# A change to a kernel

A Trainium2 kernel in raw Bass. Each change is traced through the code before it is run; then its result is given, and at the end why.

## The inputs

The reference program's inputs, by name, type and shape:

~~~text
x: float32 [8, 256, 128]
cond_1024: float32 [8, 128]
mask_Bx1x1xS_ff0: float32 [8, 1, 1, 256]
L0_cond_router_W: float32 [256, 8]
L0_cond_router_bias: float32 [8]
L0_cond_w1: float32 [128, 256]
L0_cond_w3: float32 [128, 256]
L0_cond_w2: float32 [256, 128]
L0_cond_W1e: float32 [8, 128, 128]
L0_cond_W2e: float32 [8, 128, 128]
L1_cond_W_router: float32 [8, 256]
L1_cond_router_bias: float32 [8]
L1_cond_s_w1: float32 [2, 256, 128]
L1_cond_s_w3: float32 [2, 256, 128]
L1_cond_s_w2: float32 [2, 128, 256]
L1_cond_r_w1: float32 [8, 128, 128]
L1_cond_r_w2: float32 [8, 128, 128]
L2_cond_W: float32 [128, 256]
L2_cond_b: float32 [128]
L2_cond_alpha: float32 [128]
L3_cond_c_attn_w: float32 [128, 384]
L3_cond_c_attn_b: float32 [384]
L3_cond_c_proj_w: float32 [128, 128]
L3_cond_c_proj_b: float32 [128]
L3_cond_uk_w: float32 [128, 128]
L3_cond_uk_b: float32 [128]
L3_cond_uv_w: float32 [128, 128]
L3_cond_uv_b: float32 [128]
~~~

## The kernel

This version passes the check below. Parts that the changes do not touch are left out, as marked.

~~~python
from contextlib import ExitStack
import numpy as np
import concourse.bass as bass
from concourse import mybir
F32 = mybir.dt.float32
BF16 = mybir.dt.bfloat16
F16 = mybir.dt.float16
U32 = mybir.dt.uint32
ACT = mybir.ActivationFunctionType
ALU = mybir.AluOpType
AX = mybir.AxisListType
P = 128
B, T, D = 8, 256, 128
E = 8
H, HD = 16, 8
G, J = 4, 4
HP = 32
SHARED = (2, 4)
SHARED_SCALE = (0.5 / 3.0, 0.5 / 8.0)
GATE_SCALE = (1.0 / 3.0, 1.0 / 4.0)
CHUNKS = (32,) * 8
STARTS = tuple(sum(CHUNKS[:i]) for i in range(len(CHUNKS)))
NC = len(CHUNKS)
QT = 64
NT = T // QT
NEG = -1.0e5
SC = float(1.0 / np.sqrt(HD))
EPS = 1e-9
XP = 32
ZR = 128
NHT, NHB, NHG = 3, 8, 4
TAIL = 3
QZ_ACT = ((), (), (0, 1, 2, 3), (0, 1, 2, 3))
CU = (8, 4, 2, 2)
EAGER = .1
EARLY = {6: 0, 7: 1}
SHIFT = 16.0
ONES = 24
NPT = 8
HW = HD + 1
ACT_LAST = ("E", "S", "K", "Q", "GT")
ENGINES = ("pe", "act", "dve", "pool")
SLACK = {"pe": .1, "act": .05, "dve": .05, "pool": 9.}
WINDOW = {"pe": .88, "act": .45, "dve": .68, "pool": 9.}
def columns(*parts):
    at, out = 0, {}
    for *name, width in parts:
        out[name[0] if len(name) == 1 else tuple(name)] = (at, width)
        at += width
    return out, at
SMALL, N_SMALL = columns(("cond", P), ("wrx0", E), ("wrt0", E), ("wrx1", E), ("wrt1", E), ("rb0", E), ("rb1", E),
                         ("alpha", 1), ("b2", 1), ("ident", P), ("iota", E), ("selc", E))
UP, N_UP = columns(("w1", 0, 256), ("w3", 0, 256), ("e1", 0, E * P), ("w1", 1, 512), ("w3", 1, 512), ("e1", 1, E * P))
DOWN, N_DOWN = columns(("w2", 0, 256), ("e2", 0, E * P), ("w2", 1, 512), ("e2", 1, E * P))
PIECES = ((0, 0, 512), (0, 512, 1536), (1, 1536, 2560), (1, 2560, 3584))
WS = 256.0
GS = 256.0
BS = 256.0
REC, N_REC = columns(("wh", P), ("wz", P))
ATT, N_ATT = columns(("wq", P), ("wk", P), ("wv", P), ("wp", P), ("uk", G * P), ("uv", P), ("qb", 1), ("kb", 1),
                     ("ukb", G), ("pb", 1), ("uvb", 1), ("vb", P), ("causal", P), ("hm", J),
                     ("sk", 1), ("mk", 1), ("hmk", G * H), ("maskt", B * 2))
def keys_of(t, kb):
    return min(P, QT * (t + 1) - P * kb)
def combos(t, a):
    return range(a * CU[t], (a + 1) * CU[t])
def costs(key):
    k, c = key[0], key[1] if len(key) > 1 else 0
    if k == "W":
        a, b = PIECES[key[2]][1:]
        return {"act": (.18 + (b - a) * .00085,), "dve": (.16 + (b - a) * .00104,)}
    if k == "Y":
        n = CHUNKS[c] * B
        return {"pe": (.0017 * n * min(512 // n, SHARED[key[2]] if key[3] == "s" else E),)}
    if k == "A":
        return {"pe": ((.67, .48, .32, .43)[c],), "dve": (.69 if c != 2 else .55,)}
    if k == "S":
        return {"pe": (.43 if key[4] == c // 2 else .22,), "act": (.69,)}
    if k == "QZ" and key[2] in QZ_ACT[c] and key[3]:
        return {"act": (.75, .75)}
    if k == "XS" and c < 2:
        return {}
    return {
        "XS": {"act": (.41,), "dve": (.42,)}, "R": {"pe": (.17,), "dve": (.17,)}, "RT": {"act": (.21, .25)},
        "RS": {"dve": (.5, .5)}, "RD": {"dve": (.2, .4)}, "RC": {"dve": (.5, .17)}, "RG": {"pool": (1.5,)},
        "GT": {"pe": (.21,), "act": (.37,)}, "SA": {"pe": (.65,), "act": (.59,), "dve": (.69,)},
        "SB": {"pe": (.65,), "dve": (.69,)}, "E": {"pe": (.65,), "act": (.59,)}, "M": {"pe": (.22,), "dve": (.69,)},
        "YE": {"dve": (.42,)}, "YH": {"act": (.41,)}, "YL": {"dve": (.42,)}, "Z": {"act": (.43,)}, "C": {"pe": (.66,)},
        "IK": {"pe": (.6,), "dve": (.18, .18, .18, .57, .57, .57, .57, .65, .2)}, "VD": {"dve": (.25, 1.22)},
        "VI": {"pe": (.48,), "dve": (.8,)}, "MB": {"act": (.41,), "dve": (.42, .42)}, "X3": {"dve": (.6,)},
        "KP": {"pe": (.86,), "act": (.69,), "dve": (.75,)}, "QP": {"pe": (.86,), "act": (.69,), "dve": (.75,)},
        "K": {"pe": (.43,), "act": (.69,)}, "Q": {"pe": (.43,), "act": (.6,)}, "QZ": {"dve": (.35, .35)},
        "V": {"pe": (.48,), "dve": (.69,)}, "L": {"dve": (.2,)}, "MT": {"pe": (.55,), "act": (.25,), "dve": (.45,)},
        "EI": {"act": (.25,)}, "AV": {"pe": (.4,)}, "AC": {"act": (.6,)}, "X": {"pe": (.85,), "dve": (.26, .29)},
        "TR": {"pe": (.25,), "dve": (.42,)}, "O": {"pe": (.86,), "dve": (.75,)},
        "STEP": {"pe": (.22,)}, "GATE": {"act": (.18,)}, "SCAN": {"dve": (.2,)}, "NEW": {"act": (.18,)}, "DECAY": {"dve": (.22,)},
    }[k]
def landed(key):
    if key[0] == "W":
        return (7.2, 7.7, 9.0, 10.0)[key[2]]
    if key[0] == "Y" and key[1] == 0:
        return (9.0, 14.0)[key[2]]
    return {"XS": 15.0, "IK": 25.0, "MB": 25.0}.get(key[0], 7.0)
def schedule(units):
    chain = [(kind, t) for t in range(T) for kind in ("DECAY", "STEP", "GATE", "SCAN", "NEW")]
    needs, banked, number, queues = {}, set(), {}, {}
    for n, (key, bank, need) in enumerate(units):
        needs[key], number[key] = need, n
        if bank:
            banked.add(key)
    for key in chain:
        kind, t = key
        c = chunk_of(t)
        before_t = [(("NEW", t - 1), "act")] if t else []
        number[key] = -1
        needs[key] = [(k, of, next(iter(costs(key)))) for k, of in {
            "DECAY": [(("Z", c), "act")] + before_t, "STEP": [(("C", c), "pe")] + before_t, "GATE": [(("STEP", t), "pe")],
            "SCAN": [(("GATE", t), "act"), (("DECAY", t), "dve")], "NEW": [(("SCAN", t), "dve")]}[kind]]
    for key in chain + [u[0] for u in units]:
        family = (key[:3] if key[0] in ("R", "SA", "SB", "E", "M", "GT") else key if key[0] == "Y" else
                  key[0] if key[0] in ("STEP", "GATE", "SCAN", "NEW", "DECAY") else "P" if key[0] in ("KP", "QP") else key[:2])
        for eng, parts in costs(key).items():
            for i in range(len(parts)):
                queues.setdefault((eng, family), []).append((key, i))
    end = {(("XS", 0), "pool"): 7.0, (("XS", 1), "pool"): 11.3}
    free = {"pe": 5.0, "act": 7.0, "dve": 8.0, "pool": 13.5}
    last = {eng: (None, 0.0) for eng in ENGINES}
    soon = dict.fromkeys(ENGINES, 1e9)
    users = [None] * (NHT + TAIL)
    lists, nth, bank_of, before = {eng: [] for eng in ENGINES}, {}, {}, {}
    hb_users, hg_users, sa_users, s_users, av_done = [], [], [], [], [0]
    hb_at, hg_at = {}, {}
    open_at = {NHT: ("NEW", T - 1), NHT + 1: ("NEW", STARTS[-1]), NHT + 2: ("NEW", T - 1)}
    def bank():
        at = []
        for i, k in enumerate(users):
            first = (open_at[i], "act") if i >= NHT else None
            free_by = (k, "act" if k[0] in ACT_LAST else "dve") if k else first
            if (first and first not in end) or (free_by and free_by not in end):
                continue
            at.append((max(end[free_by] if free_by else 0.0, end[first] if first else 0.0) + .1, i))
        return min(at) if at else None
    y_of = lambda k: ("Y", k[1], k[2], "e" if k[0] == "M" else "s", k[3])
    def start(key, part, eng):
        kind, at = key[0], max(free[eng], landed(key))
        if part:
            return at
        mine = costs(key)
        hop = .08 if number[key] >= 0 else .05
        for e in ENGINES[:ENGINES.index(eng)]:
            if e in mine:
                if (key, e) not in end:
                    return None
                at = max(at, end[key, e] + .08)
        for k, of, by in needs[key]:
            if by == eng:
                e = "dve" if of == "dma" else of
                if (k, e) not in end:
                    return None
                at = max(at, end[k, e] + (2.3 if of == "dma" else .03 if e == eng else hop))
        if eng == "pe":
            if key in banked:
                b = bank()
                if b is None or any((k, "dve" if of == "dma" else of) not in end for k, of, _ in needs[key]):
                    return None
                at = max(at, b[0])
            if kind == "E" and len(hb_users) >= NHB:
                m = (("M",) + hb_users[-NHB][1:], "dve")
                if m not in end:
                    return None
                at = max(at, end[m] - .6)
            if kind in ("M", "SB"):
                if len(hg_users) >= NHG and (y_of(hg_users[-NHG]), "pe") not in end:
# ... lines 174 to 180 left out
        if eng == "act":
            if kind == "E" and hb_at[key] >= NHB:
                at = max(at, end[("M",) + hb_users[hb_at[key] - NHB][1:], "dve"] + .08)
            if kind == "SA" and sa_users.index(key):
                k = (sa_users[sa_users.index(key) - 1], "dve")
                if k not in end:
                    return None
                at = max(at, end[k] + .08)
            if kind == "S" and s_users.index(key) >= NPT:
                av = (("AV",) + s_users[s_users.index(key) - NPT][1:], "pe")
                if av not in end:
                    return None
                at = max(at, end[av] + .08)
        if eng == "dve":
            if kind in ("M", "SB") and hg_at[key] >= NHG:
                at = max(at, end[y_of(hg_users[hg_at[key] - NHG]), "pe"] + .08)
            if kind == "SA" and sa_users.index(key):
                k = (("SB",) + sa_users[sa_users.index(key) - 1][1:], "dve")
                if k not in end:
                    return None
                at = max(at, end[k] + .03)
        return at
    def earlier(key):
        _, c, l, _ = key
        return ([("M", c - 1, l, i) for i in range(E * CHUNKS[c - 1] * B // 512)] +
                [("SB", c - 1, l, i) for i in range(max(1, SHARED[l] * CHUNKS[c - 1] * B // 512))])
    def fits(key, eng, at, cost):
        if number[key] < 0 or at >= soon[eng] or at + cost <= soon[eng] + SLACK[eng]:
            return True
        k, done = last[eng]
        return cost > WINDOW[eng] and k in ("STEP", "NEW", "SCAN") and at <= done + .15
    def foresee(key, at):
        kind, t = key
        gate = at + .43 if kind == "STEP" else at
        scan = gate + .23 if kind in ("STEP", "GATE") else at
        new = scan + .25 if kind != "NEW" else at
        ready = new + .24
        c = chunk_of(t + 1) if t + 1 < T else None
        ready = 1e9 if c is None or (("C", c), "pe") not in end else max(ready, end[("C", c), "pe"])
        if kind == "STEP":
            soon["act"] = gate
        if kind in ("STEP", "GATE"):
            soon["dve"] = scan
        if kind in ("GATE", "SCAN"):
            soon["act"] = new
        if kind == "NEW":
            soon["act"] = ready + .43
        if kind in ("SCAN", "NEW"):
            soon["dve"] = ready + .66 - .24
        soon["pe"] = ready
    while queues:
        found = []
        for (eng, family), queue in queues.items():
            key, part = queue[0]
            at = start(key, part, eng)
            if at is not None and fits(key, eng, at, costs(key)[eng][part]):
                found.append((at, eng, number[key], family))
        assert found, (soon, {q: v[0] for q, v in queues.items()})
        t0, eng = min(f[:2] for f in found)
        at, _, _, family = min((f for f in found if f[1] == eng and f[0] <= t0 + EAGER), key=lambda f: f[2:3] + f[:1])
        key, part = queues[eng, family].pop(0)
        if not queues[eng, family]:
            del queues[eng, family]
        kind, parts = key[0], costs(key)[eng]
        if eng == "pe":
            if key in banked:
                i = bank()[1]
                bank_of[key], before[key], users[i] = i, users[i], key
            if kind == "E":
                hb_at[key] = len(hb_users)
                hb_users.append(key)
            if kind in ("M", "SB"):
                hg_at[key] = len(hg_users)
                hg_users.append(key)
            if kind == "SA":
                sa_users.append(key)
            if kind == "S":
                s_users.append(key)
            if kind == "AV":
                av_done[0] += 1
        free[eng] = at + parts[part]
        lists[eng].append((key, part if len(parts) > 1 else None))
        if part == len(parts) - 1:
            end[key, eng] = free[eng] + (.17 if eng == "pe" else 0)
            if number[key] >= 0:
                nth[eng, key] = sum(1 for k, i in lists[eng] if number[k] >= 0 and i in (None, len(costs(k)[eng]) - 1))
        if number[key] < 0:
            if kind == "DECAY":
                soon["dve"] = max(soon["dve"] + .24, free[eng] + .05)
            else:
                last[eng] = kind, free[eng]
                foresee(key, at)
    return lists, nth, bank_of, before, hg_at, hb_at, end
def plan():
    units = []
    def add(key, bank, *needs):
        units.append((key, bank, needs))
    projections = []
    def keys_and_queries(t):
        for i in range(2):
            t0 = QT * t + XP * i
            add(("X3", t0), False, (("NEW", t0 + XP - 1), "act", "dve"))
        ready = (("X3", QT * t + XP), "dve", "pe")
        for kind in "KQ":
            i = len(projections)
            add((kind + "P", t), True, ready, (("VI", 1), "dve", "act"),
                *([((*projections[i - 2], G - 1), "pe", "act")] if i >= 2 else []))
            projections.append((kind, t))
            for g in range(G):
                if kind == "K":
                    add(("K", t, g), True, (("KP", t), "dve", "pe"), (("MB", 3), "dve", "act"), (("MB", 3), "act", "act"))
                else:
                    add(("Q", t, g), True, (("QP", t), "dve", "pe"),
                        *([(("MT", t - 2, B // 2 - 1), "pe", "act")] + [(("QZ", t - 2, g, i), *qz_engine(t - 2, g, i, "act"))
                                                                       for i in range(2)] if t >= 2 else []))
                    for i in range(2):
                        eng, to = qz_engine(t, g, i, None)
                        add(("QZ", t, g, i), False, (("Q", t, g), "act", eng),
                            *([(("S", t - 2, B - 1, 1, (t - 2) // 2), "pe", eng)] if t >= 2 else []))
        for i in range(2):
            add(("V", t, i), True, ready)
    def qz_engine(t, g, i, by):
        return "act" if g in QZ_ACT[t] and i else "dve", by
    def maxima(t, p):
        for b in (2 * p, 2 * p + 1):
            for a in range(H // 2 // CU[t]):
                gs = sorted({c // 2 for c in combos(t, a)})
                add(("A", t, b, a), True,
                    *[(("K", t2, g), "act", "pe") for g in gs for t2 in range(t + 1)],
                    *[(("QZ", t, c // 2, c % 2), *qz_engine(t, c // 2, c % 2, "pe")) for c in combos(t, a)])
        add(("L", t, p), False, (("A", t, 2 * p + 1, H // 2 // CU[t] - 1), "dve", "dve"))
        add(("MT", t, p), True, (("L", t, p), "dve", "pe"),
            *([(("X", t - 2, p), "pe", "act")] if t >= 2 else []))
        add(("EI", t, p), False, (("MT", t, p), "dve", "act"),
            (("E", NC - 1, 1, E * CHUNKS[-1] * B // 512 - 1), "act", "act"))
    def attend(t, ahead=0):
        for p in range(B // 2):
# ... lines 318 to 320 left out
            for b in (2 * p, 2 * p + 1):
                for gg in range(2):
                    for kb in range(t // 2 + 1):
                        add(("S", t, b, gg, kb), True, (("MT", t, p), "dma", "pe"),
                            (("YE", NC - 1, 1), "dve", "act"))
                        add(("AV", t, b, gg, kb), False, (("S", t, b, gg, kb), "act", "pe"),
# ... lines 327 to 337 left out
    mm3 = lambda n: 3 * n / 2.4
    for i, (l, a, b) in enumerate(PIECES):
        add(("W", l, i), False,
            *([(("RC", 0, 0), "dve", "act")] if l else []))
    for c in range(NC):
        n = CHUNKS[c] * B
        k = n // P
        for l in range(2):
# ... lines 346 to 354 left out
            we = [(("W", l, 2 * l + 1), "dve", "pe")] if c == 0 else []
            half = [(0, min(2, k))] + ([(2, k)] if k > 2 else [])
            for r, (a, b) in enumerate(half):
                add(("R", c, l, r), True, *x, *([(("RG", c - 1, l), "pool", "dve")] if c else []))
            add(("RT", c, l), False, (("R", c, l, len(half) - 1), "dve", "act"),
# ... lines 360 to 368 left out
            f = 512 // n
            fs = min(f, SHARED[l])
            wide = 60 + fs * n * .84, 100 + fs * n * 1.05
            for i in range(SHARED[l] // fs):
# ... lines 373 to 384 left out
            if l == 0:
                add(("YH", c), False, (("YE", c, 0), "dve", "act"), *[(u, "pe", "act") for u in x_users(c - 1, 1)])
                add(("YL", c), False, (("YH", c), "act", "dve"))
        end = STARTS[c] + CHUNKS[c]
        add(("Z", c), False, (("YE", c, 1), "dve", "act"),
            *([(("SCAN", end - ZR - 1), "dve", "act")] if end > ZR else []))
# ... lines 391 to 413 left out
def x_users(c, l):
    if c < 0:
        return []
    n = CHUNKS[c] * B
    f = 512 // n
    return ([("R", c, l, r) for r in range((n // P + 1) // 2)] + [("E", c, l, i) for i in range(E // f)] +
            [(s, c, l, i) for s in ("SA", "SB") for i in range(SHARED[l] // min(f, SHARED[l]))])
def chunk_of(t):
    return max(i for i in range(NC) if STARTS[i] <= t)
def build(nc, x_in, small_in, up_in, down_in, rec_in, att_in, maskr_in, out):
    lists, nth, bank_of, before, hg_of, hb_of, _ = plan()
    with ExitStack() as ctx:
        def sb(name, shape, dt=F32):
            return ctx.enter_context(nc.sbuf_tensor(name, shape, dt))
        def ps(name):
            return ctx.enter_context(nc.psum_tensor(name, [P, 512], F32))
        def sem(name):
            return ctx.enter_context(nc.semaphore(name))
# ... lines 432 to 441 left out
        sel = sb("sel", [P, E, P], F16)
# ... lines 443 to 451 left out
        both = sb("both", [P, 2, 4, 2, E])
# ... lines 453 to 459 left out
        id16 = sb("id16", [P, P], F16)
# ... lines 461 to 505 left out
        cbk = [ps("cbk0"), ps("cbk1")]
        vbk = ps("vbk")
# ... lines 508 to 529 left out
        decay = sem("decay")
        blend = sem("blend")
        h_full = sem("h_full")
        stored = [sem("stored0"), sem("stored1")]
        rows_in = [[sem(f"rows_in{o}{p}") for p in range(B // 2)] for o in range(2)]
        def S(name):
            a, n = SMALL[name]
            return small[:, a:a + n]
        def D(l, name, i):
            a, _ = DOWN[name, l]
            return down[:, a + i * P:a + i * P + P]
        def x_part(c, l, part, cols):
            return xsp1[:, part, cols] if l else xsp0[:, c % 2, part, cols]
        def A(name, i=None, w=P):
            a, n = ATT[name]
            return att[:, a:a + n] if i is None else att[:, a + i * w:a + i * w + w]
# ... lines 546 to 549 left out
        for key, _ in lists["pe"]:
# ... lines 551 to 559 left out
        def cols(c):
            return slice(STARTS[c] * B, (STARTS[c] + CHUNKS[c]) * B)
# ... lines 562 to 591 left out
            def split_x(c):
                n = CHUNKS[c] * B
                pool.wait_ge(in_x[c], 16)
                nc.gpsimd.tensor_copy(xsp0[:, c % 2, 0, 0:n], x[:, cols(c)]).then_inc(x_hi, 1)
                pool.wait_ge(x_hi, c + 1)
                nc.gpsimd.tensor_tensor(xsp0[:, c % 2, 1, 0:n], x[:, cols(c)], xsp0[:, c % 2, 0, 0:n],
                                        ALU.subtract).then_inc(x_split, 1)
# ... lines 599 to 605 left out
            def link(ins):
                chain[0] += 1
                ins.then_inc(pool_link, 1)
                pool.wait_ge(pool_link, chain[0])
# ... lines 610 to 627 left out
        def _(act):
# ... lines 629 to 634 left out
            def unit(key, part):
# ... lines 636 to 643 left out
                elif kind == "XS":
                    _, c = key
                    n = CHUNKS[c] * B
                    act.wait_ge(in_x[c], 16)
                    act.wait_ge(pe_done, max(nth["pe", u] for u in x_users(c - 2, 0)))
                    nc.scalar.activation(xsp0[:, c % 2, 0, 0:n], x[:, cols(c)], ACT.Copy).then_inc(act_done, 1)
                elif kind == "Z":
                    _, c = key
                    act.wait_ge(dve_done, nth["dve", ("YE", c, 1)])
                    if STARTS[c] + CHUNKS[c] > ZR:
                        act.wait_ge(blend, STARTS[c] + CHUNKS[c] - ZR)
                    else:
                        act.wait_ge(pool_set, 1)
# ... lines 657 to 677 left out
                elif kind == "GT":
                    _, c, l = key
                    n = CHUNKS[c] * B
                    if c:
                        act.wait_ge(pe_done, nth["pe", ("M", c - 1, l, E * CHUNKS[c - 1] * B // 512 - 1)])
                    nc.scalar.activation(gt[0:2 * E, l, 0:n], hid[bank_of[key]][0:2 * E, 0:n], ACT.Copy).then_inc(act_done, 1)
                elif kind == "YH":
                    _, c = key
                    n = CHUNKS[c] * B
                    act.wait_ge(dve_done, nth["dve", ("YE", c, 0)])
                    if c:
                        act.wait_ge(pe_done, max(nth["pe", u] for u in x_users(c - 1, 1)))
                    nc.scalar.activation(xsp1[:, 0, 0:n], x[:, cols(c)], ACT.Copy).then_inc(act_done, 1)
                elif kind == "SA":
                    _, c, l, j = key
                    n = min(512, SHARED[l] * CHUNKS[c] * B)
                    i = sa_key.index(key)
                    if i:
                        act.wait_ge(dve_done, nth["dve", sa_key[i - 1]])
                    nc.scalar.activation(sth[:, 0:n], hid[bank_of[key]][:, 0:n], ACT.Tanh,
                                         scale=0.5 / WS).then_inc(act_done, 1)
                elif kind == "E":
                    _, c, l, e = key
                    i = hb_of[key]
                    if i >= NHB:
                        act.wait_ge(dve_done, nth["dve", ("M",) + hb_key[i - NHB][1:]])
                    nc.scalar.activation(hb[:, i % NHB, :], hid[bank_of[key]][:], ACT.Gelu, scale=1 / WS).then_inc(act_done, 1)
                elif kind in ("KP", "QP"):
                    i = kq_order[key]
                    if i >= 2:
                        k = kq_key[i - 2]
                        act.wait_ge(pe_done, nth["pe", (k[0][0], k[1], G - 1)])
                    nc.scalar.activation(kq[:, i % 2, 0, :], hid[bank_of[key]][:], ACT.Identity,
                                         bias=A("kb" if kind == "KP" else "qb")).then_inc(act_done, 1)
                elif kind == "K":
                    _, t, g = key
                    act.wait_ge(dve_done, nth["dve", ("MB", 3)])
                    nc.scalar.activation(kp[:, g, :, t * QT:(t + 1) * QT], hid[bank_of[key]][:].rearrange("p (b t) -> p b t", b=B),
                                         ACT.Identity, bias=ones[:, 0:1]).then_inc(act_done, 1)
                elif kind == "Q":
                    _, t, g = key
                    if t >= 2:
                        act.wait_ge(pe_done, nth["pe", ("MT", t - 2, B // 2 - 1)])
                        for i in range(2):
                            if ("act", ("QZ", t - 2, g, i)) not in nth:
                                act.wait_ge(dve_done, nth["dve", ("QZ", t - 2, g, i)])
                    nc.scalar.activation(fq[:, t % 2, g], hid[bank_of[key]][:].rearrange("p (b t) -> p b t", b=B),
                                         ACT.Copy).then_inc(act_done, 1)
                elif kind == "QZ":
# ... lines 727 to 732 left out
                    if part:
                        i.then_inc(act_done, 1)
                elif kind == "MT":
                    _, t, p = key
                    if t >= 2:
                        act.wait_ge(pe_done, nth["pe", ("X", t - 2, p)])
                    nc.scalar.activation(eimg[0:H, 4 * (t % 2) + p, :], hid[bank_of[key]][0:H, 0:2 * QT], ACT.Copy,
                                         scale=-1.0 / SHIFT).then_inc(act_done, 1)
                elif kind == "EI":
                    _, t, p = key
                    act.wait_ge(dve_done, nth["dve", ("MT", t, p)])
                    e = eimg[0:H, 4 * (t % 2) + p, :]
                    nc.scalar.activation(e, e, ACT.Exp, scale=SC * SHIFT).then_inc(act_done, 1)
                elif kind == "AC":
                    _, t, p = key
                    i = t * B // 2 + p
                    act.wait_ge(pe_done, nth["pe", ("AV", t, 2 * p + 1, 1, t // 2)])
                    if i >= 2:
                        act.wait_ge(pe_done, nth["pe", ("X", *divmod(i - 2, B // 2))])
                    nc.scalar.activation(avs[:, i % 2, :], abk[i % 2][:], ACT.Copy).then_inc(act_done, 1)
                elif kind == "S":
                    _, t, b, gg, kb = key
                    ks = keys_of(t, kb)
                    i = s_order[key]
                    if i >= NPT:
                        act.wait_ge(pe_done, nth["pe", ("AV",) + s_key[i - NPT][1:]])
                    else:
                        act.wait_ge(dve_done, nth["dve", ("YE", NC - 1, 1)])
                    nc.scalar.activation(pt[0:ks, i % NPT, :], hid[bank_of[key]][0:ks, :], ACT.Exp,
                                         bias=A("maskt", b * 2 + kb, 1)[0:ks], scale=SC).then_inc(act_done, 1)
            new = vps.rearrange("p (b o) -> p b o", o=2)[:, :, 1]
            for key, part in lists["act"]:
                if key[0] == "GATE":
                    t = key[1]
                    c = chunk_of(t)
                    o = (t - STARTS[c]) * B
                    act.wait_ge(gate_pre, t + 1)
                    nc.scalar.activation(d1[:, t % 2, :, 0], cbk[c % 2][:, o:o + B], ACT.Tanh, scale=0.5).then_inc(gate_th, 1)
                elif key[0] == "NEW":
                    t = key[1]
                    act.wait_ge(blend, t + 1)
                    nc.scalar.activation(hs[:, t + 1, :], new, ACT.Tanh).then_inc(h_full, 1)
                else:
                    unit(key, part)
        @block.tensor
        def _(pe):
            def free(key):
                k = before[key]
                if bank_of[key] >= NHT:
                    pe.wait_ge(h_full, STARTS[-1] + 1 if bank_of[key] == NHT + 1 else T)
                if k:
                    eng = "act" if k[0] in ACT_LAST else "dve"
                    pe.wait_ge(act_done if eng == "act" else dve_done, nth[eng, k])
            def unit(key):
                kind = key[0]
                if key in bank_of:
                    free(key)
                    hk = hid[bank_of[key]]
                if kind == "IK":
                    pe.wait_ge(in_att, 32)
                    for g in range(G):
                        pe.matmul(hk[:, g * B:g * B + B], A("uk", g), S("cond")[:, 0:B], start=True, stop=True)
                    m = pe.matmul(hk[:, G * B:G * B + B], A("uv"), S("cond")[:, 0:B], start=True, stop=True)
                elif kind == "R":
                    _, c, l, r = key
                    k = CHUNKS[c] * B // P
                    x_ready(kind, c, l)
                    for i in range(2 * r, min(2 * r + 2, k)):
                        for j, (px, pw) in enumerate(((0, 0), (0, 1), (1, 0))):
                            m = pe.matmul(hk[:, i * E:i * E + E], x_part(c, l, px, slice(i * P, i * P + P)), wrx[:, l, pw],
                                          start=j == 0, stop=j == 2)
                elif kind == "GT":
                    _, c, l = key
                    k = CHUNKS[c] * B // P
                    pe.wait_ge(gates_made, nth["pool", ("RG", c, l)])
                    for i in range(k):
                        m = pe.matmul(hk[0:2 * E, i * P:i * P + P], g2[:, l, i, :], id16[:], start=True, stop=True)
                elif kind in ("SA", "SB"):
                    _, c, l, j = key
                    x_ready(kind, c, l)
                    n = CHUNKS[c] * B
                    f = min(512 // n, SHARED[l])
                    for i in range(f):
                        m = times_x(hk[:, i * n:i * n + n], c, l, "w1" if kind == "SA" else "w3", j * f + i)
                elif kind == "E":
                    _, c, l, e = key
                    x_ready(kind, c, l)
                    n = CHUNKS[c] * B
                    f = 512 // n
                    for i in range(f):
                        m = times_x(hk[:, i * n:i * n + n], c, l, "e1", e * f + i)
                elif kind == "M":
# ... lines 825 to 828 left out
                    for i in range(f):
                        m = pe.matmul(hk[:, i * n:i * n + n], sel[:, e * f + i, :], gt[:, l, 0:n], start=True, stop=True)
                elif kind == "Y":
                    _, c, l, of, e = key
# ... lines 833 to 839 left out
                    if c == 0 and first:
                        pe.wait_ge(in_down[l], 16)
                    f = min(512 // n, SHARED[l]) if shared else 512 // n
                    for i in range(f):
                        m = pe.matmul(ybk[l][:, 0:n], D(l, "w2" if shared else "e2", e * f + i),
                                      hg[:, hg_of[made] % NHG, i * n:i * n + n], start=first and i == 0,
                                      stop=last_y[c, l] == key and i == f - 1)
                elif kind == "C":
# ... lines 848 to 851 left out
                    if c >= 2:
                        pe.wait_ge(gate_th, STARTS[c - 1])
                    cb = cbk[c % 2][:, 0:n]
                    pe.matmul(cb, wz, x[:, cols(c)], start=True, stop=True)
                    for i in range(2):
                        m = pe.matmul(cb, idb[:], b2[:, i:i + 1].broadcast_to([P, n]), start=False, stop=True,
                                      skip_group_check=True)
                elif kind in ("KP", "QP"):
                    _, t = key
# ... lines 861 to 876 left out
                elif kind == "A":
                    _, t, b, a = key
                    cs, nk = combos(t, a), QT * (t + 1)
                    for t2 in range(t + 1):
                        pe.wait_ge(act_done, max(nth["act", ("K", t2, c // 2)] for c in cs))
                    for c in cs:
                        z = ("QZ", t, c // 2, c % 2)
# ... lines 884 to 891 left out
                    pe.matmul(hk[:, 0:len(cs) * nk], twice[:, t % 2, :],
                              seen.rearrange("p (c k) -> p c k", c=1).broadcast_to([P, len(cs), nk]), start=True, stop=True)
                    for i, c in enumerate(cs):
                        m = pe.matmul(hk[:, i * nk:i * nk + nk],
                                      qz[:, t % 2, b, c // 2, 2 * (c % 2):2 * (c % 2) + 2, :].rearrange("p j q -> p (j q)"),
                                      kp[:, c // 2, b, 0:nk], start=False, stop=True, skip_group_check=True)
                elif kind == "MT":
                    _, t, p = key
                    pe.wait_ge(dve_done, nth["dve", ("L", t, p)])
                    for i in range(2):
                        for g in range(G):
                            pe.matmul(hk[0:H, i * QT:i * QT + QT], kbd[:, g, 2 * p + i, :], fq[:, t % 2, g, 2 * p + i, :],
                                      start=i == 0 and g == 0, stop=True, skip_group_check=True)
                    for i in range(2):
                        m = pe.matmul(hk[0:H, (2 + i) * QT:(3 + i) * QT], left[:, 4 * (t % 2) + p, i * H:i * H + H], stack[:],
                                      start=False, stop=True, skip_group_check=True)
                elif kind == "VI":
                    _, i = key
# ... lines 910 to 912 left out
                elif kind == "X":
                    _, t, p = key
                    pe.wait_ge(act_done, nth["act", ("AC", t, p)])
                    for g in range(G):
                        pe.matmul(hk[:, g * P:g * P + P], avs[:, p % 2, g * P:g * P + P], S("ident"), start=g == 0,
                                  stop=True, is_transpose=True, skip_group_check=True)
                    pe.wait_ge(act_done, nth["act", ("EI", t, p)])
                    for i in range(2):
                        m = pe.matmul(hk[QT * i:QT * i + QT, :].rearrange("p (h r) -> p h r", r=HP)[:, :, 0:HW],
                                      eimg[0:H, 4 * (t % 2) + p, i * QT:i * QT + QT], vimgx[0:H, 2 * p + i],
                                      start=False, stop=True, skip_group_check=True)
                elif kind == "TR":
                    _, t, u = key
# ... lines 926 to 929 left out
                elif kind == "S":
# ... lines 931 to 933 left out
                    for i in range(2):
                        g = 2 * gg + i
                        m = pe.matmul(hk[0:ks, i * J * QT:(i + 1) * J * QT], kp[:, g, b, kb * P:kb * P + ks],
                                      qz[:, t % 2, b, g, :, :].rearrange("p j q -> p (j q)"), start=i == 0, stop=True,
                                      skip_group_check=True)
                    if kb == t // 2:
                        m = pe.matmul(hk[0:ks, :], cz[:, 0:ks],
                                      ident[:, o:o + QT].rearrange("p (h q) -> p h q", h=1).broadcast_to([P, 2 * J, QT]),
                                      start=False, stop=True, skip_group_check=True)
                elif kind == "AV":
                    _, t, b, gg, kb = key
                    ks = keys_of(t, kb)
                    i = t * B // 2 + b // 2
                    if (b % 2, gg, kb) == (0, 0, 0):
                        if i >= 2:
                            pe.wait_ge(act_done, nth["act", ("AC", *divmod(i - 2, B // 2))])
                        for t2 in range(t + 1):
                            pe.wait_ge(dve_done, nth["dve", ("V", t2, 1)])
                    pe.wait_ge(act_done, nth["act", ("S", t, b, gg, kb)])
                    w = pt[0:ks, s_order["S", t, b, gg, kb] % NPT, :]
                    for r in range(2):
                        g = 2 * gg + r
                        for j in range(J):
                            at = (b * H + J * g + j) * HW
                            m = pe.matmul(abk[i % 2][HP * j:HP * j + HP, g * P + QT * (b % 2):g * P + QT * (b % 2) + QT],
                                          vx[0:ks, kb, at:at + HP], w[:, (r * J + j) * QT:(r * J + j + 1) * QT],
                                          start=(b % 2, g, kb) == (0, 0, 0), stop=True, skip_group_check=True)
                elif kind == "O":
                    _, t = key
                    pe.wait_ge(dve_done, nth["dve", ("TR", t, 1)])
                    m = pe.matmul(hk[:], A("wp"), on[:, t % 2, :], start=True, stop=True)
                m.then_inc(pe_done, 1)
            def x_ready(kind, c, l):
                if l:
                    pe.wait_ge(dve_done, nth["dve", ("YL", c)])
                elif c < 2:
                    pe.wait_ge(x_split, c + 1)
                else:
                    pe.wait_ge(dve_done, nth["dve", ("XS", c)])
                if c == 0 and kind[0] in "SE":
                    pe.wait_ge(dve_done, nth["dve", ("W", l, 2 * l + (kind == "E"))])
            def times_x(into, c, l, name, i):
                a, n = UP[name, l][0] + i * P, CHUNKS[c] * B
                for j, (pw, px) in enumerate(((0, 0), (0, 1), (1, 0))):
                    m = pe.matmul(into, up[:, pw, a:a + P], x_part(c, l, px, slice(0, n)), start=j == 0, stop=j == 2)
                return m
            pe.wait_ge(in_small, 16)
            for l in range(2):
                m = pe.matmul(hid[0][:, l * E:l * E + E], S("cond"), S(f"wrt{l}"), start=True, stop=True)
            m.then_inc(cond_pe, 1)
            pe.wait_ge(consts, 1)
            pe.wait_ge(pool_set, 2)
            for key, _ in lists["pe"]:
                if key[0] == "STEP":
                    t = key[1]
                    c = chunk_of(t)
                    o = (t - STARTS[c]) * B
                    if t:
                        pe.wait_ge(h_full, t)
                    pe.matmul(cbk[c % 2][:, o:o + B], wh, hs[:, t, :], start=False, stop=True,
                              skip_group_check=True).then_inc(gate_pre, 1)
                else:
                    unit(key)
        @block.vector
        def _(dve):
            chain, done = [0], [0]
            def link(ins, wait=True):
                chain[0] += 1
                ins.then_inc(dve_link, 1)
                if wait:
                    dve.wait_ge(dve_link, chain[0])
            tts = nc.vector.tensor_tensor
            tsc = nc.vector.tensor_scalar
            stt = nc.vector.scalar_tensor_tensor
            dve.wait_ge(in_small, 16)
            nc.vector.tensor_copy(ident[:], S("ident"))
            nc.vector.tensor_copy(id16[:], S("ident"))
            for l in range(2):
                tsc(rb5[:, l], S(f"rb{l}"), 0.5, None, ALU.add)
            nc.vector.tensor_copy(sel[:], S("selc").rearrange("p (e o) -> p e o", o=1).broadcast_to([P, E, P]))
            tsc(leak[:], S("alpha"), -1.0, 1.0, ALU.mult, ALU.add)
            tsc(idb[:], S("ident"), 1 / BS, None, ALU.mult)
            link(tsc(b2[:, 0:1], S("b2"), BS, None, ALU.mult))
            stt(b2[:, 1:2], S("b2"), BS, b2[:, 0:1], ALU.mult, ALU.subtract)
            for l in range(2):
                link(nc.vector.tensor_copy(wrx[:, l, 0, :], S(f"wrx{l}")))
                tts(wrx[:, l, 1, :], S(f"wrx{l}"), wrx[:, l, 0, :], ALU.subtract)
            dve.wait_ge(cond_pe, 1)
            tc_copy = nc.vector.tensor_copy(tc[:].rearrange("p l e -> p (l e)"), hid[0][:, 0:2 * E])
            tc_copy.then_inc(consts, 1)
            dve.wait_ge(consts, 1)
            def unit(key, part):
                kind = key[0]
                last = part is None or part == len(costs(key)["dve"]) - 1
                if not part:
                    if ("pe", key) in nth:
                        dve.wait_ge(pe_done, nth["pe", key])
                    if kind in ("IK", "VD", "W") and done[0]:
                        dve.wait_ge(dve_done, done[0])
                if key in bank_of:
                    hk = hid[bank_of[key]]
                if kind in ("SA", "SB"):
                    w = slice(0, min(512, SHARED[key[2]] * CHUNKS[key[1]] * B))
                elif kind in ("YL", "YE"):
                    w = slice(0, CHUNKS[key[1]] * B)
# ... lines 1039 to 1045 left out
                elif kind == "IK":
                    if part == 0:
                        link(tts(fx[:], hk[:, 0:G * B].rearrange("p (g b) -> p g b", g=G),
                                 A("ukb").rearrange("p (g o) -> p g o", o=1).broadcast_to([P, G, B]), ALU.add), wait=False)
                    elif part == 1:
                        dve.wait_ge(dve_link, chain[0])
# ... lines 1052 to 1055 left out
                    elif part in (3, 4):
                        if part == 3:
                            dve.wait_ge(dve_link, chain[0])
                        for g in (2 * part - 6, 2 * part - 5):
                            tts(kbd[:, g, :, :], fk[:, g, :].rearrange("p (b o) -> p b o", o=1).broadcast_to([P, B, H]),
                                A("hmk", g, H).rearrange("p (o h) -> p o h", o=1).broadcast_to([P, B, H]), ALU.mult)
                    elif part in (5, 6):
                        dve.wait_ge(pool_set, 3)
                        for of, piece, r in ((0, 0, 0), (0, 1, 1), (0, 0, 2)) if part == 5 else ((1, 0, 0), (1, 0, 1), (1, 1, 2)):
                            nc.vector.tensor_copy(spread[:, of, piece, :].rearrange("p (h r d) -> p h r d", r=4, d=HD)[:, :, r, :],
                                                  id16[:].rearrange("p (h d) -> p h d", d=HD))
                    elif part == 7:
                        for o in range(2):
                            nc.vector.tensor_copy(twice[:, o, :].rearrange("p (j q) -> p j q", j=2),
                                                  ident[:, o * QT:o * QT + QT].rearrange("p (j q) -> p j q", j=1).broadcast_to([P, 2, QT]))
                        tts(stack[:], S("ident")[:, 0:QT], S("ident")[:, QT:P], ALU.add)
                        nc.vector.tensor_reduce(jmask[:], S("ident").rearrange("p (j q) -> p j q", j=2), AX.X, ALU.add)
# ... lines 1073 to 1080 left out
                elif kind == "X3":
                    _, t0 = key
                    dve.wait_ge(h_full, t0 + XP)
                    i = tts(x3[:, :, t0:t0 + XP].rearrange("p b t -> p t b"),
                            x[:, t0 * B:(t0 + XP) * B].rearrange("p (t b) -> p t b", b=B),
                            hs[:, t0 + 1:t0 + XP + 1, :], ALU.add)
                elif kind == "MB":
# ... lines 1088 to 1090 left out
                    C = A("causal").rearrange("p (o k) -> p o k", o=1).broadcast_to([P, 2, P])
# ... lines 1092 to 1097 left out
                elif kind == "R":
                    _, c, l, r = key
                    k = CHUNKS[c] * B // P
                    a, b = 2 * r, min(2 * r + 2, k)
                    if c:
                        dve.wait_ge(act_done, nth["act", ("RT", c - 1, l)])
                    i = tts(lg[:, l, a:b, :], hk[:, a * E:b * E].rearrange("p (k e) -> p k e", e=E),
                            tc[:, l:l + 1, :].broadcast_to([P, b - a, E]), ALU.add)
                elif kind == "RS":
                    _, c, l = key
# ... lines 1108 to 1253 left out
            def hg_free(key):
                i = hg_of[key]
                if i >= NHG:
                    k = hg_key[i - NHG]
                    y = ("Y", k[1], k[2], "e" if k[0] == "M" else "s", k[3])
                    dve.wait_ge(pe_done, nth["pe", y])
            for key, part in lists["dve"]:
                if key[0] == "DECAY":
                    t = key[1]
                    if t:
                        dve.wait_ge(h_full, t)
                    else:
                        dve.wait_ge(in_rec, 32)
# ... lines 1267 to 1277 left out
def padded(a):
    lead = a.shape[:-2]
    out = np.zeros(lead + (G, J, HP), a.dtype)
    for r in range(3):
        out[..., r * HD:(r + 1) * HD] = a.reshape(lead + (G, J, HD))
    return out.reshape(lead + (G * J * HP,))
def constants():
# ... lines 1285 to 1290 left out
    return {
        "ident": np.eye(P, dtype=np.float32), "iota": np.tile(np.arange(E, dtype=np.float32), (P, 1)),
# ... lines 1293 to 1298 left out
def kernel(**inputs):
# ... lines 1300 to 1306 left out
    def pack(layout, total, blocks):
        out = np.zeros((P, total), np.float32)
        for name, (at, width) in layout.items():
            out[:, at:at + width] = (blocks if name in blocks else con)[name]
        return out
    L0, L1, L2, L3 = (lambda n, l=l: a[f"L{l}_cond_{n}"] for l in range(4))
    small = pack(SMALL, N_SMALL, {
        "cond": np.tile(a["cond_1024"].T, (1, P // B)), "wrx0": L0("router_W")[:D], "wrt0": L0("router_W")[D:],
# ... lines 1315 to 1336 left out
    args = [nc.dram_tensor(n, v.shape, mybir.dt.from_np(v.dtype), kind="ExternalInput").ap() for n, v in arrays.items()]
    out = nc.dram_tensor("out_dram", (P, B, T), F32, kind="ExternalOutput").ap()
# ... lines 1339 to 1342 left out
~~~

## The check

Each version is built for the chip and then run in the instruction-level simulator with its race detector on. The run must end, and the outputs must be finite and agree with the reference within bounds. A version can fail by a data race, a semaphore race, a deadlock, NaN or inf, wrong values, a read of memory that it has not written, or a refusal by the build. The simulator fills memory that was never written with NaN and refuses most reads of bytes that still belong to an earlier tile.

## Change 1, to the kernel above

~~~diff
--- before.py
+++ after.py
@@ -33,6 +33,7 @@
 QZ_ACT = ((), (), (0, 1, 2, 3), (0, 1, 2, 3))
 CU = (8, 4, 2, 2)
 EAGER = .1
+DENSE = .62
 EARLY = {6: 0, 7: 1}
 SHIFT = 16.0
 ONES = 24
@@ -130,7 +131,7 @@
     lists, nth, bank_of, before = {eng: [] for eng in ENGINES}, {}, {}, {}
     hb_users, hg_users, sa_users, s_users, av_done = [], [], [], [], [0]
     hb_at, hg_at = {}, {}
-    open_at = {NHT: ("NEW", T - 1), NHT + 1: ("NEW", STARTS[-1]), NHT + 2: ("NEW", T - 1)}
+    open_at = {NHT: ("NEW", T - 1), NHT + 1: ("NEW", T - 1), NHT + 2: ("NEW", T - 1)}
     def bank():
         at = []
         for i, k in enumerate(users):
@@ -271,6 +272,13 @@
                 last[eng] = kind, free[eng]
                 foresee(key, at)
     return lists, nth, bank_of, before, hg_at, hb_at, end
+def warming(order):
+    at = [i for i, (key, _) in enumerate(order) if key[0] == "STEP"]
+    out = {}
+    for i, j in zip(at, at[1:]):
+        work = sum(costs(key)["pe"][0] for key, _ in order[i + 1:j] if key[0] != "MT")
+        out[order[i][0][1]] = max(0, round((DENSE - work) / .107))
+    return out
 def plan():
     units = []
     def add(key, bank, *needs):
@@ -779,7 +787,7 @@
             def free(key):
                 k = before[key]
                 if bank_of[key] >= NHT:
-                    pe.wait_ge(h_full, STARTS[-1] + 1 if bank_of[key] == NHT + 1 else T)
+                    pe.wait_ge(h_full, T)
                 if k:
                     eng = "act" if k[0] in ACT_LAST else "dve"
                     pe.wait_ge(act_done if eng == "act" else dve_done, nth[eng, k])
@@ -983,6 +991,9 @@
             m.then_inc(cond_pe, 1)
             pe.wait_ge(consts, 1)
             pe.wait_ge(pool_set, 2)
+            repeats = warming(lists["pe"])
+            same = id16[:].rearrange("p (o n) -> p o n", o=1).broadcast_to([P, 2, P])
+            pe.matmul(cbk[1][:, 256:512], id16[:], same, start=True, stop=True, skip_group_check=True)
             for key, _ in lists["pe"]:
                 if key[0] == "STEP":
                     t = key[1]
@@ -992,6 +1003,9 @@
                         pe.wait_ge(h_full, t)
                     pe.matmul(cbk[c % 2][:, o:o + B], wh, hs[:, t, :], start=False, stop=True,
                               skip_group_check=True).then_inc(gate_pre, 1)
+                    for i in range(repeats.get(t, 0)):
+                        pe.matmul(cbk[(c + 1) % 2][:, 256:512], id16[:], same, start=False, stop=True,
+                                  skip_group_check=True)
                 else:
                     unit(key)
         @block.vector
~~~

### Trace

1. Hunks in order.
 - Adds the constant `DENSE = .62`.
 - `open_at[NHT + 1]` moves from `("NEW", STARTS[-1])` to `("NEW", T - 1)`: planned opening of one tail bank.
 - Adds the function `warming`, which maps a step number to a repeat count.
 - `free` in the tensor block waits `h_full >= T` for every tail bank.
 - PE prologue: computes `repeats`, builds `same` from `id16` as [128, 2, 128], and adds one matmul into `cbk[1][:, 256:512]` with `start=True`.
 - After each STEP, adds `repeats.get(t, 0)` matmuls into `cbk[(c + 1) % 2][:, 256:512]` with `start=False`. No semaphore is added.

2. Plan change. Does a later opening leave a unit without a bank? `bank()` skips a tail index whose `first` is not in `end`; the three ordinary indices 0..2 have `first = None` and keep rotating. The two other tail banks already used `("NEW", T - 1)`. The chain `STEP`, `GATE`, `SCAN`, `NEW` takes no bank from `users`, so `NEW` 255 does not depend on that opening. The emitted wait agrees with the plan: `pe.wait_ge(h_full, T)` is met by the 256th `then_inc(h_full, 1)`, and the plan puts a tail unit on PE only after `NEW` 255 has an end. STEP 255 therefore stands earlier on PE, and no cycle through `h_full` forms. Lines 174 to 180 of `start` are left out, but the diff leaves them alone.

3. `warming`. `lists["pe"]` holds `(key, part)` pairs. Every key there came from a queue built from `costs(key).items()` with engine `pe`, so `costs(key)["pe"][0]` exists. For an empty gap, (.62 - 0) / .107 = 5.79 rounds to 6; with a C in the gap, (.62 - .66) is negative and `max` gives 0. `zip(at, at[1:])` gives counts for t = 0..254; t = 255 has none, and `.get(t, 0)` returns 0. At most 255 * 6 = 1530 matmuls are added. Skipping `MT` costs only time.

4. Operands. `id16` is declared `[P, P]` in F16. Stationary is 128 by 128, moving is 2 * 128 = 256 columns with step 0 on the middle dimension, and the output is 256 fp32, bytes 1024 to 2047 of a 2 KiB bank. This is within the limit of one bank. A 2-D output against a 3-D broadcast moving operand already appears in `S`: `hk[0:ks, :]` against `ident...broadcast_to([P, 2 * J, QT])`. Rearranging with a unit axis is the form used in `A`, `"p (c k) -> p c k", c=1`. Both matmul inputs are F16. Legal.

5. Who writes `id16` before PE reads it? DVE executes `nc.vector.tensor_copy(id16[:], S("ident"))` in its prologue, then the `link` calls, then `tc_copy.then_inc(consts, 1)`. PE executes `pe.wait_ge(consts, 1)` before the first new matmul. The `id16` copy has no increment of its own, so is it covered? The Trainium skill on PSUM states that the VectorE queue is strict FIFO, and its VectorE page says the next operation does not start until the pipe empties except where one is not held. Between the copy and `tc_copy` come many operations plus three waits on `dve_link` and a wait on `cond_pe`; each `link` waits for completion of an instruction issued after the copy. That copy is long finished when `consts` rises. No later printed line writes `id16`; it is only read, by `GT` and by `spread` copies.

6. Are columns 256:512 of the `cbk` banks free? Each chunk has `n = 32 * 8 = 256`; `C` writes `cbk[c % 2][:, 0:n]`, STEP writes `o:o + B` with `o` at most 31 * 8 = 248, so the highest column is 255. GATE reads the same range. Columns 256:512 have no user until a tail unit takes the bank.

7. Written-bits. The prologue matmul with `start=True` clears the bits of all of `cbk[1]`; could it destroy a live chunk? It precedes the loop, and C for chunk 1 comes inside the loop with its own `start=True`. Repeats at t = 0..31 go to `cbk[1]`, right half, and either accumulate onto the prologue's identity or, after C(1) clears the bits, overwrite. They do not set or clear bits in 0:256, so C's two `start=False` additions and the STEPs still find their own bits set.
 Chunk 1, t = 32..63: repeats go to `cbk[0]`, right half, never written before. C(0) ran with `start=True` on that bank before STEP 0, clearing the whole bank's bits, so the first repeat overwrites and no NaN is added. C(2) on the same bank clears again, with the same outcome.
 Growth is bounded: even 1530 identity sums stay finite, and nothing reads them.

8. Bank conflict with the GATE read, which is on ACT. In the middle of a chunk, t = 40: c = 1, GATE reads `cbk[1]` and repeats write `cbk[0]`. Different banks. At the boundary, t = 32: repeats write `cbk[0]`, which GATE 31 read. Can GATE 31 still run? STEP 32 first has `pe.wait_ge(h_full, 32)`; the 32nd increment is on NEW 31, which waits `blend >= 32`. GATE 31 precedes NEW 31 on ACT by the plan (NEW needs SCAN, which needs GATE), and ACT is strict FIFO. The SCAN wait on `gate_th` sits in lines 1267 to 1277, left out, but the tanh output `d1` is its input and that code is unchanged. The repeats follow STEP 32 on PE, where the skill says matmuls start and complete in program order. So the read has ended.
 For t = 0 there is no `h_full` wait, and the target `cbk[1]` has had no GATE yet.

9. Last chunk. t = 224..254 has c = 7, so repeats write `cbk[0]`. That is the bank the old guard `STARTS[-1] + 1` released early: chunk 6 used `cbk[0]`, and its last GATE is ordered before STEP 224. A tail unit there, drained by ACT or DVE during chunk 7, would now meet the repeats. The second and fourth hunks close it: the first tail use waits for `h_full = 256`, after STEP 255, with all repeats earlier in PE order. The exact list behind `hid[NHT:]` is left out, but all three tail indices now carry the same bound.

10. Semaphores. The added matmuls increment nothing, so `gate_pre` still counts one per STEP, and `pe_done` follows `nth`. The recomputed plan supplies both `before` and `nth`, so the waits match the new bank order. `C` keeps `gate_th >= STARTS[c - 1]`, and its program order against repeats in its bank needs no wait.

11. Weighing. The riskiest access is the repeat into the idle `cbk` bank, at chunk boundaries and in chunk 7. `pe.wait_ge(h_full, t)` closes the former, and `pe.wait_ge(h_full, T)` in `free` the latter. No fault remains on the printed lines; the residue is the hidden bank list. The forecast is a pass.

Verdict before the run: it passes the check (chance of passing: 87 in 100).

### Result

The version passed the check. It also gave the right result on a Trainium2 chip.

## Why change 1 passed

A near version failed with a data race:

~~~text
PsumBankConflict: PSUM bank conflict (core 0): DVE WRITE(vbk) and the earlier PE WRITE(vbk) both use PSUM bank 4, partitions 0-31, and nothing orders them: the earlier instruction is PE instruction #237 and engine DVE is only synchronized with PE instructions through #236.
Prior Instruction I-2837 :  PE Matmult out=[dt.float32@vbk_set+64:[[512, 128], [1, 448]]] in=[dt.float16@sel_set:[[1024, 128], [1, 448]], dt.float16@id16_set:[[128, 128], [1, 128]]] start_tensor_calc=True stop_tensor_calc=True tile_size=(128, 128) tile_position=(0, 0) 
[cut]
~~~

From that version to this one:

~~~diff
--- before.py
+++ after.py
@@ -34,5 +34,5 @@
 CU = (8, 4, 2, 2)
 EAGER = .1
-DENSE = .7
+DENSE = .62
 EARLY = {6: 0, 7: 1}
 SHIFT = 16.0
@@ -132,5 +132,5 @@
     hb_users, hg_users, sa_users, s_users, av_done = [], [], [], [], [0]
     hb_at, hg_at = {}, {}
-    open_at = {NHT: ("NEW", T - 1), NHT + 1: ("NEW", STARTS[-1]), NHT + 2: ("NEW", T - 1)}
+    open_at = {NHT: ("NEW", T - 1), NHT + 1: ("NEW", T - 1), NHT + 2: ("NEW", T - 1)}
     def bank():
         at = []
@@ -277,8 +277,6 @@
     out = {}
     for i, j in zip(at, at[1:]):
-        work = sum(costs(key)["pe"][0] for key, _ in order[i:j])
-        n = int((DENSE - work) * 2400) // 16 * 16
-        if n >= 64:
-            out[order[i][0][1]] = min(n, 448)
+        work = sum(costs(key)["pe"][0] for key, _ in order[i + 1:j] if key[0] != "MT")
+        out[order[i][0][1]] = max(0, round((DENSE - work) / .107))
     return out
 def plan():
@@ -790,5 +788,5 @@
                 k = before[key]
                 if bank_of[key] >= NHT:
-                    pe.wait_ge(h_full, STARTS[-1] + 1 if bank_of[key] == NHT + 1 else T)
+                    pe.wait_ge(h_full, T)
                 if k:
                     eng = "act" if k[0] in ACT_LAST else "dve"
@@ -994,5 +992,7 @@
             pe.wait_ge(consts, 1)
             pe.wait_ge(pool_set, 2)
-            warm_up = warming(lists["pe"])
+            repeats = warming(lists["pe"])
+            same = id16[:].rearrange("p (o n) -> p o n", o=1).broadcast_to([P, 2, P])
+            pe.matmul(cbk[1][:, 256:512], id16[:], same, start=True, stop=True, skip_group_check=True)
             for key, _ in lists["pe"]:
                 if key[0] == "STEP":
@@ -1004,7 +1004,6 @@
                     pe.matmul(cbk[c % 2][:, o:o + B], wh, hs[:, t, :], start=False, stop=True,
                               skip_group_check=True).then_inc(gate_pre, 1)
-                    if t in warm_up:
-                        n = warm_up[t]
-                        pe.matmul(vbk[:, 512 - n:512], id16[:], sel[:].rearrange("p e n -> p (e n)")[:, 0:n], start=True, stop=True,
+                    for i in range(repeats.get(t, 0)):
+                        pe.matmul(cbk[(c + 1) % 2][:, 256:512], id16[:], same, start=False, stop=True,
                                   skip_group_check=True)
                 else:
~~~

The riskiest access is a repeat that writes PSUM while another engine uses the same bank. It follows `.then_inc(gate_pre, 1)` on the STEP and has no increment of its own, so ACT and DVE may proceed while it runs.

What keeps it right is the target `cbk[(c + 1) % 2][:, 256:512]`. GATE reads `cbk[c % 2]`, the other bank. At a chunk change `pe.wait_ge(h_full, t)` comes first. In chunk 7 the target is `cbk[0]`. `open_at` and `pe.wait_ge(h_full, T)` keep tail units out until the repeats are issued. The prologue's `start=True` defines `cbk[1]`'s right half before the first `start=False` repeat.

The near version wrote `vbk[:, 512 - n:512]`. Its message names PE #237, output `vbk_set+64` with 448 columns, against a DVE write of `vbk`, bank 4, with DVE ordered only through #236. Likely #236 is the STEP and the DVE write the SCAN; `vps` over `vbk` is not printed.

The deciding rule, from the skill's PSUM page and the message: two engines must be ordered by bank and quadrant, even on disjoint columns.

The trace in hindsight. The forecast was right. Steps 8 and 9 decided it: the repeat's bank is not the one GATE reads, and tail use waits for `h_full` 256. Recounted: .62 / .107 = 5.79 gives 6 repeats; 255 * 6 = 1530; highest STEP column 31 * 8 + 7 = 255. Step 8 rested partly on the left-out SCAN wait for `gate_th`, and step 9 on the unprinted list behind `hid[NHT:]`; the simulator pass shows no race there, and the chip run gave the right result. The trace did not name `vbk`, which this version leaves alone. The near version on a chip: not run.

To carry over. When filler matmuls are added after the increment that releases other engines, check that their whole PSUM bank, not just their columns, is idle for those engines until a later wait, including any early hand-over of that bank.
